# A change to a kernel

A Trainium2 kernel in Tile. Each change is traced through the code before it is run; then its result is given, and at the end why.

## The inputs

From the reference program:

~~~python
kernel_name = 'mk_flamingo_gated_d1_seqx_r4_ec1fc5'
~~~

The reference program's inputs, by name, type and shape:

~~~text
x: float32 [32, 256, 256]
ctx_1024: float32 [32, 77, 256]
g_xattn: float32 [1]
g_ffn: float32 [1]
L0_xattn_ln_g: float32 [256]
L0_xattn_ln_b: float32 [256]
L0_xattn_w_in: float32 [1024, 256]
L0_xattn_wp_w1: float32 [128, 256]
L0_xattn_wp_b1: float32 [128]
L0_xattn_wp_ln_g: float32 [128]
L0_xattn_wp_ln_b: float32 [128]
L0_xattn_wp_w2: float32 [3, 128]
L0_xattn_wp_b2: float32 [3]
L0_xattn_w_out: float32 [256, 1024]
L0_xattn_b_out: float32 [256]
L0_ffn_Wq: float32 [256, 256]
L0_ffn_Wk: float32 [256, 256]
L0_ffn_Wv: float32 [256, 256]
L0_ffn_Wo: float32 [256, 256]
L0_ffn_Wff: float32 [256, 256]
~~~

## The kernel

This version passes the check below.

~~~python
from contextlib import ExitStack
import concourse.bass as bass
import concourse.tile as tile
from concourse import mybir
from concourse.masks import make_identity
from concourse._compat import with_exitstack
F32 = mybir.dt.float32
AF = mybir.ActivationFunctionType
ALU = mybir.AluOpType
AX = mybir.AxisListType
PSUM = bass.MemoryType.PSUM
P = 128
H = 8
HF = 16
EPS = 1e-5
TINY = 1e-24
class InOrder:
    def __init__(self, tc, engine):
        self._tc, self._engine = tc, engine
    def __getattr__(self, name):
        method = getattr(self._engine, name)
        return lambda *args, **kw: self._tc.keep_in_program_order(method(*args, **kw))
@with_exitstack
def gated_block_kernel(
    ctx: ExitStack,
    tc: tile.TileContext,
    x: bass.AP,
    cx: bass.AP,
    g_xattn: bass.AP,
    g_ffn: bass.AP,
    ln_g: bass.AP,
    ln_b: bass.AP,
    w_in: bass.AP,
    wp_w1: bass.AP,
    wp_b1: bass.AP,
    wp_ln_g: bass.AP,
    wp_ln_b: bass.AP,
    wp_w2: bass.AP,
    wp_b2: bass.AP,
    w_out: bass.AP,
    b_out: bass.AP,
    Wq: bass.AP,
    Wk: bass.AP,
    Wv: bass.AP,
    Wo: bass.AP,
    Wff: bass.AP,
    out: bass.AP,
):
    nc = tc.nc
    B, S, D = x.shape
    M = cx.shape[1]
    NT = S // P
    NTOK = B * S
    NCTX = B * M
    GB = 4
    HD = H * P
    const = ctx.enter_context(tc.tile_pool(name="const", bufs=1))
    pa = ctx.enter_context(tc.tile_pool(name="pa", bufs=2))
    sw = ctx.enter_context(tc.tile_pool(name="sw", bufs=1))
    ps = ctx.enter_context(tc.tile_pool(name="ps", bufs=3, space=PSUM))
    ps_s = ctx.enter_context(tc.tile_pool(name="ps_s", bufs=2, space=PSUM))
    ps_z = ctx.enter_context(tc.tile_pool(name="ps_z", bufs=1, space=PSUM))
    pe, act, dve, pool = (
        InOrder(tc, e) for e in (nc.tensor, nc.scalar, nc.vector, nc.gpsimd)
    )
    x_v = x.rearrange("b (p t) d -> p b t d", t=NT)
    o_v = out.rearrange("b (p t) d -> p b t d", t=NT)
    c_v = cx.rearrange("b m d -> (b m) d")
    ident = const.tile([P, P], F32, name="ident")
    make_identity(nc, ident)
    ones = const.tile([P, P], F32, name="ones")
    dve.memset(ones, 1.0)
    nhalf = const.tile([P, 16], F32, name="nhalf")
    dve.memset(nhalf, -0.5)
    nquart = const.tile([P, H], F32, name="nquart")
    dve.memset(nquart, -0.25)
    phalf = const.tile([H, 1], F32, name="phalf")
    dve.memset(phalf, 0.5)
    gcol = const.tile([P, 2], F32, name="gcol")
    bcol = const.tile([P, 2], F32, name="bcol")
    with nc.allow_non_contiguous_dma(reason="256 values, once"):
        act.dma_start(out=gcol, in_=ln_g.rearrange("(c p) -> p c", p=P))
        act.dma_start(out=bcol, in_=ln_b.rearrange("(c p) -> p c", p=P))
    gates = const.tile([P, 2], F32, name="gates")
    act.dma_start(out=gates[:, 0:1], in_=g_xattn.partition_broadcast(P))
    act.dma_start(out=gates[:, 1:2], in_=g_ffn.partition_broadcast(P))
    winT = const.tile([P, 2, HD], F32, name="winT")
    woutT = const.tile([P, H, D], F32, name="woutT")
    ffw = {}
    for name in ("q", "k", "v"):
        ffw[name] = const.tile([P, 2, D], F32, name=f"w_{name}")
    w_of = const.tile([P, 2, 2 * D], F32, name="w_of")
    kT_all = const.tile([P, 2, NCTX], F32, name="kT_all")
    mv_x = const.tile([P, B * NT, 2], F32, name="mv_x")
    rstd_x = const.tile([P, B * NT], F32, name="rstd_x")
    nmr_x = const.tile([P, B * NT], F32, name="nmr_x")
    aw = const.tile([P, 2, H], F32, name="aw")
    tg = const.tile([P, 2], F32, name="tg")
    def rsqrt_of(r, v):
        rows, n = v.shape
        pool.tensor_tensor(r, v, nhalf[0:rows, 0:n], ALU.pow)
    def rsqrt(src, v, n, tag, rows=P, least=None):
        r = src.tile([rows, n], F32, tag=tag, name=tag)
        if least is None:
            pool.tensor_scalar(r, v, EPS, None, ALU.add)
        else:
            pool.tensor_scalar(r, v, least, None, ALU.max)
        rsqrt_of(r, r)
        return r
    def mm_tile():
        return ps.tile([P, 512], F32, tag="mm", name="mm")
    def head_stats(src, rows, n, tag):
        st = pa.tile([rows, n, 6], F32, tag=f"{tag}st", name=f"{tag}st")
        for i in range(n):
            dve.bn_stats(st[:, i, :], src(i))
        t = pa.tile([rows, 4, n], F32, tag=f"{tag}t", name=f"{tag}t")
        s, d, m2, n2 = (t[:, i, :] for i in range(4))
        dve.tensor_tensor(s, st[:, :, 1], st[:, :, 4], ALU.add)
        dve.tensor_tensor(d, st[:, :, 1], st[:, :, 4], ALU.subtract)
        dve.tensor_tensor(m2, st[:, :, 2], st[:, :, 5], ALU.add)
        dve.scalar_tensor_tensor(d, d, P / 4.0, d, ALU.mult, ALU.mult)
        dve.scalar_tensor_tensor(s, s, P / 4.0, s, ALU.mult, ALU.mult)
        dve.tensor_tensor(m2, m2, d, ALU.add)
        dve.tensor_tensor(n2, m2, s, ALU.add)
        dve.tensor_scalar(d, m2, P - 1.0, None, ALU.add)
        dve.reciprocal(d, d)
        return m2, n2, d
    def transpose_in(src):
        pt = mm_tile()
        for t in range(NT):
            for c in range(2):
                pe.transpose(
                    pt[:, c * S + t * P : c * S + (t + 1) * P],
                    src[:, t, c * P : (c + 1) * P],
                    ident,
                )
        return pt
    fvx = []
    nrx = const.tile([P, 4, 2 * H], F32, name="nrx")
    kept = [{} for _ in range(B)]
    given = set()
    def run(b, stage, *which):
        key = (b, stage.__name__, which)
        if key not in given:
            given.add(key)
            stage(b, *which)
    def load_x(b):
        xt = pa.tile([P, NT, D], F32, tag="x", name="x", bufs=8)
        nc.sync.dma_start(out=xt, in_=x_v[:, b])
        return xt
    def load_queries(b):
        kept[b]["x"] = load_x(b)
    def norm_inputs(b):
        xn = pa.tile([P, NT, D], F32, tag="xn", name="xn", bufs=1)
        for t in range(NT):
            i = b * NT + t
            pool.tensor_scalar(
                xn[:, t, :], kept[b]["x"][:, t, :], mv_x[:, i, 0:1], rstd_x[:, i : i + 1],
                ALU.subtract, ALU.mult,
            )
        kept[b]["xn"] = xn
    def transpose_inputs(b):
        k = kept[b]
        pt = transpose_in(k["xn"])
        xT = pa.tile([P, 2, S], F32, tag="xTc", name="xTc", bufs=1)
        for c in range(2):
            act.activation(
                xT[:, c, :], pt[:, c * S : (c + 1) * S], AF.Identity,
                bias=bcol[:, c : c + 1], scale=gcol[:, c : c + 1],
            )
        k["xTc"] = xT
    def halves_due(b):
        def least(b):
            return 2 * ((min(b, B - 1) * M + M - 1) // P + 1)
        return max(least(b), (least(b) + least(b + 1) + 1) // 2) if b >= 0 else 0
    def key_features(b):
        for half in range(halves_due(b - 1), halves_due(b)):
            i, hh = half // 2, half % 2
            rows = min(P, NCTX - i * P)
            if not fvx:
                for tag in ("wA", "wB"):
                    t = sw.tile([P, 2, HD], F32, tag=tag, name="fvx")
                    fvx.extend(t[:, j, :] for j in range(2))
            fv = fvx[i % 4][0:rows]
            pf = mm_tile()
            for c in range(2):
                pe.matmul(
                    pf[0:rows, :], lhsT=kT_all[:, c, i * P : i * P + rows],
                    rhs=winT[:, c, hh * 512 : (hh + 1) * 512],
                    start=(c == 0), stop=(c == 1),
                )
            act.copy(fv[:, hh * 512 : (hh + 1) * 512], pf[0:rows, :])
    def measure_keys(b):
        for i in range(halves_due(b - 1) // 2, halves_due(b) // 2):
            rows = min(P, NCTX - i * P)
            fv = fvx[i % 4][0:rows]
            nr = nrx[0:rows, i % 4, :]
            m2, n2, rt = head_stats(lambda h: fv[:, h * P : (h + 1) * P], rows, H, "k")
            pool.tensor_tensor(nr[:, 0:H], n2, nquart[0:rows], ALU.pow)
            dve.scalar_tensor_tensor(nr[:, H : 2 * H], m2, P - 1.0, rt, ALU.min, ALU.mult)
    def align_keys(b):
        k = kept[b]
        k["fv"] = sw.tile([P, 4, D], F32, tag="ct", name="fv", bufs=2).rearrange(
            "p a d -> p (a d)"
        )[0:M]
        k["nr"] = pa.tile([M, 2 * H], F32, tag="nr", name="nr")
        at = 0
        while at < M:
            i, row = divmod(b * M + at, P)
            n = min(P - row, M - at)
            nc.sync.dma_start(out=k["fv"][at : at + n], in_=fvx[i % 4][row : row + n])
            nc.sync.dma_start(out=k["nr"][at : at + n], in_=nrx[row : row + n, i % 4, :])
            at += n
    MA = 64
    MR = M - MA
    SL = MA + 32
    def weigh_keys(b):
        k = kept[b]
        k["dk"] = pa.tile([M, H // 2, 2, SL], F32, tag="dk", name="dk", bufs=1)
        pool.tensor_tensor(k["nr"], k["nr"], aw[0:M].rearrange("p w h -> p (w h)"), ALU.mult)
    def scale_keys(b):
        k = kept[b]
        dve.tensor_tensor(
            k["dk"],
            eyes.unsqueeze(1).to_broadcast([M, H // 2, 2, SL]),
            k["nr"][:, 0:H].rearrange("m (g i) -> m g i", i=2).unsqueeze(3).to_broadcast(
                [M, H // 2, 2, SL]
            ),
            ALU.mult,
        )
        for i in range(2):
            dve.tensor_copy(
                k["dk"][:, :, i, M + 16 * i], k["nr"][:, H + i : 2 * H : 2]
            )
    def transpose_keys(b, hh):
        k = kept[b]
        if hh == 0:
            k["fvT"] = pa.tile([P, H, SL], F32, tag="fvT", name="fvT", bufs=2)
        pt = mm_tile()
        for i in range(4):
            h = hh * 4 + i
            pe.matmul(
                pt[:, i * SL : (i + 1) * SL], lhsT=k["fv"][:, h * P : (h + 1) * P],
                rhs=k["dk"][:, h // 2, h % 2, :], start=True, stop=True,
            )
        out = k["fvT"][:, hh * 4 : hh * 4 + 4, :].rearrange("p h m -> p (h m)")
        (act.copy if hh == 0 else dve.tensor_copy)(out, pt[:, 0 : 4 * SL])
    def paired(pt, k, pair, rhs):
        for c in range(2):
            for i in range(2):
                h = 4 * pair + 2 * c + i
                pe.matmul(
                    pt[MA * i : MA * (i + 1), c * S : (c + 1) * S],
                    lhsT=k["fvT"][:, h, 0:MA], rhs=rhs[:, h, :], start=True, stop=True,
                )
    def key_outputs(b, pair):
        k = kept[b]
        if "vw" not in k:
            k["vw"] = pa.tile([P, 5, D], F32, tag="vw", name="vw", bufs=2)
        pg = mm_tile()
        if pair < 2:
            paired(pg, k, pair, woutT)
            out = k["vw"][:, 2 * pair : 2 * pair + 2, :].rearrange("p g c -> p (g c)")
            (act.copy if pair == 0 else dve.tensor_copy)(out, pg)
            return
        for i in (1, 0):
            for j in range(4):
                n = 32 if i else MR + 1
                pe.matmul(
                    pg[32 * j : 32 * j + n, 0:D], lhsT=k["fvT"][:, 2 * j + i, MA : MA + n],
                    rhs=woutT[:, 2 * j + i, :], start=(i == 1), stop=(i == 0),
                )
        dve.tensor_tensor(k["vw"][:, 4, :], pg[:, 0:D], bias_t, ALU.add)
    def query_ratios(b):
        k = kept[b]
        k["s"] = pa.tile([P, 5, S], F32, tag="s", name="s", bufs=1)
        k["pr"] = mm_tile()
        for t in range(NT):
            pe.matmul(
                k["pr"][:, t * P : (t + 1) * P], lhsT=qrps[t].rearrange("p h w -> p (h w)"),
                rhs=ident, start=(t == 0), stop=False,
            )
    def query_scores(b, pair):
        k = kept[b]
        if pair < 2:
            pg = mm_tile()
            paired(pg, k, pair, k["fqT"])
            out = k["s"][:, 2 * pair : 2 * pair + 2, :].rearrange("p g q -> p (g q)")
            (act.copy if pair == 0 else dve.tensor_copy)(out, pg)
            return
        pg = k.pop("pr")
        for i in range(2):
            for j in range(4):
                n = MR + 16 * i
                pe.matmul(
                    pg[32 * j : 32 * j + n, 0:S], lhsT=k["fvT"][:, 2 * j + i, MA : MA + n],
                    rhs=k["fqT"][:, 2 * j + i, :], start=False, stop=(i == 1),
                )
        act.copy(k["s"][:, 4, :], pg[:, 0:S])
    def query_features(b, t, hh):
        k = kept[b]
        if hh == 0:
            k["fq", t] = pa.tile([P, HD], F32, tag="fq", name="fq", bufs=2)
        fq = k["fq", t]
        pf = mm_tile()
        for c in range(2):
            pe.matmul(
                pf, lhsT=k["xTc"][:, c, t * P : (t + 1) * P],
                rhs=winT[:, c, hh * 512 : (hh + 1) * 512],
                start=(c == 0), stop=(c == 1),
            )
        if hh == 0:
            act.copy(fq[:, 0:512], pf)
        else:
            dve.tensor_copy(fq[:, 512:1024], pf)
    def scale_queries(b, t):
        k = kept[b]
        fq = k["fq", t]
        m2, n2, rt = head_stats(lambda h: fq[:, h * P : (h + 1) * P], P, H, "q")
        rq = pa.tile([P, H], F32, tag="rq", name="rq")
        rsqrt_of(rq, n2)
        fq_h = fq.rearrange("p (h d) -> p h d", d=P)
        pool.tensor_tensor(
            fq_h, fq_h, rq.unsqueeze(2).to_broadcast([P, H, P]), ALU.mult
        )
        dve.scalar_tensor_tensor(
            qrps[t][:, :, MR], m2, P - 1.0, rt, ALU.min, ALU.mult
        )
    def transpose_queries(b, t, hh):
        k = kept[b]
        if (t, hh) == (0, 0):
            k["fqT"] = pa.tile([P, H, S], F32, tag="fqT", name="fqT", bufs=1)
        pt = mm_tile()
        for i in range(4):
            h = hh * 4 + i
            pe.transpose(
                pt[:, i * P : (i + 1) * P], k["fq", t][:, h * P : (h + 1) * P], ident
            )
        out = k["fqT"][:, hh * 4 : hh * 4 + 4, t * P : (t + 1) * P]
        src = pt.rearrange("p (h q) -> p h q", q=P)
        (dve.tensor_copy if hh else act.copy)(out, src)
    def attend(b, t):
        k = kept[b]
        po = mm_tile()
        for c in range(5):
            pe.matmul(
                po[:, 0:D], lhsT=k["s"][:, c, t * P : (t + 1) * P], rhs=k["vw"][:, c, :],
                start=(c == 0), stop=(c == 4),
            )
        dve.scalar_tensor_tensor(
            k["x"][:, t, :], po[:, 0:D], tg[:, 0:1], k["x"][:, t, :], ALU.mult, ALU.add
        )
    def ff_stats(b, t):
        k = kept[b]
        st = pa.tile([P, 6], F32, tag="st2", name="st2", bufs=4)
        mv = pa.tile([P, 2], F32, tag="mv2", name="mv2", bufs=4)
        dve.bn_stats(st, k["x"][:, t, :])
        dve.bn_aggr(mv, st)
        k["mv", t] = mv
        k["rs", t] = rsqrt(pa, mv[:, 1:2], 1, "rs2")
    def ff_norm(b, t):
        k = kept[b]
        if t == 0:
            k["xf"] = pa.tile([P, NT, D], F32, tag="xf", name="xf", bufs=1)
        dve.tensor_scalar(
            k["xf"][:, t, :], k["x"][:, t, :], k["mv", t][:, 0:1], k["rs", t][:, 0:1],
            ALU.subtract, ALU.mult,
        )
    def ff_transpose(b):
        k = kept[b]
        pt = transpose_in(k["xf"])
        xT = pa.tile([P, 2, S], F32, tag="xT", name="xT", bufs=1)
        act.copy(xT.rearrange("p c s -> p (c s)"), pt)
        k["xT"] = xT
    def ff_project(b, which):
        k = kept[b]
        xT = k["xT"]
        pp = mm_tile()
        for co in range(2):
            for c in range(2):
                pe.matmul(
                    pp[:, co * S : (co + 1) * S],
                    lhsT=ffw[which][:, c, co * P : (co + 1) * P],
                    rhs=xT[:, c, :],
                    start=(c == 0),
                    stop=(c == 1),
                )
        if which == "k":
            kT = pa.tile([P, 2, S], F32, tag="kTf", name="kTf", bufs=1)
            act.copy(kT.rearrange("p c s -> p (c s)"), pp)
            k["kTf"] = kT
        else:
            q2 = pa.tile([P, 2, 2, S], F32, tag="q2", name="q2", bufs=1)
            for i in range(2):
                act.mul(q2[:, i].rearrange("p c s -> p (c s)"), pp, par16[:, i : i + 1])
            k["q2"] = q2
    def ff_values(b):
        k = kept[b]
        pp = mm_tile()
        for t in range(NT):
            for c in range(2):
                pe.matmul(
                    pp[:, t * D : (t + 1) * D], lhsT=k["xT"][:, c, t * P : (t + 1) * P],
                    rhs=ffw["v"][:, c, :], start=(c == 0), stop=(c == 1),
                )
        v = pa.tile([P, NT, D], F32, tag="v", name="v", bufs=1)
        act.copy(v.rearrange("p t d -> p (t d)"), pp)
        k["v"] = v
    def scores(b, u):
        k = kept[b]
        g, kt = u // 2, u % 2
        sc = [ps_s.tile([P, 2, 2, S], F32, tag="sc", name="sc") for _ in range(2)]
        for j in range(4):
            rows = slice(32 * j, 32 * j + 32)
            pe.matmul(
                sc[j // 2][:, j % 2, :, :],
                lhsT=k["kTf"][rows, g, kt * P : (kt + 1) * P],
                rhs=k["q2"][rows, :, g, :],
                start=True,
                stop=True,
            )
        for jp in range(2):
            nm = pa.tile([P, 2, 2], F32, tag="nm", name="nm", bufs=4)
            dve.tensor_reduce(nm, sc[jp], AX.X, ALU.max, negate=True)
            k["sc", u, jp] = sc[jp], nm
        k["sums", u] = pa.tile([P, 4, 2], F32, tag="sums", name="sums")
    def exponents(b, u, jp):
        k = kept[b]
        sc, nm = k.pop(("sc", u, jp))
        e = pa.tile([P, 2, 2, S], F32, tag="e", name="e", bufs=5)
        for j in range(2):
            for i in range(2):
                act.activation(
                    e[:, j, i, :], sc[:, j, i, :], AF.Exp, bias=nm[:, j, i : i + 1],
                    accum_out=k["sums", u][:, 2 * jp + j, i : i + 1],
                )
        k["e", u, jp] = e
    def scale_values(b, u):
        k = kept[b]
        g, kt = u // 2, u % 2
        sums = k.pop(("sums", u))
        dve.reciprocal(sums, sums)
        dve.tensor_tensor(
            vzs[u % 2][:, :, 0:4:3, :],
            k["v"][:, kt, g * P : (g + 1) * P].rearrange("p (j i d) -> p j i d", i=2, d=16),
            sums.unsqueeze(3).to_broadcast([P, 4, 2, 16]),
            ALU.mult,
        )
    def mix_values(b, u):
        k = kept[b]
        g, kt = u // 2, u % 2
        if u == 0:
            k["zp"] = ps_z.tile([P, 2, S], F32, tag="zp", name="zp")
        es = [k.pop(("e", u, jp)) for jp in range(2)]
        for i in range(2):
            for j in range(4):
                pe.matmul(
                    k["zp"][32 * j : 32 * j + 32, g, :],
                    lhsT=vzs[u % 2][:, j, 2 * i : 2 * i + 2, :].rearrange("p i d -> p (i d)"),
                    rhs=es[j // 2][:, j % 2, i, :],
                    start=(i == 0 and kt == 0),
                    stop=(i == 1 and kt == NT - 1),
                )
        if u == 3:
            zT = pa.tile([P, 2, S], F32, tag="zT", name="zT", bufs=1)
            dve.tensor_copy(zT, k.pop("zp"))
            k["zT"] = zT
    def ff_out(b, t):
        k = kept[b]
        pu = mm_tile()
        for c in range(2):
            pe.matmul(
                pu, lhsT=k["zT"][:, c, t * P : (t + 1) * P], rhs=w_of[:, c, :],
                start=(c == 0), stop=(c == 1),
            )
        if t == 0:
            k["nn"] = pa.tile([P, 2, NT], F32, tag="nn", name="nn")
            k["u"] = pa.tile([P, NT, D], F32, tag="u", name="u")
        ge = pa.tile([P, D], F32, tag="ge", name="ge")
        act.activation(
            ge, pu[:, 0:D], AF.Square, accum_out=k["nn"][:, 0, t : t + 1]
        )
        dve.tensor_copy(k["u"][:, t, :], pu[:, D : 2 * D])
    def ff_norm_first(b):
        k = kept[b]
        k["i1"] = rsqrt(pa, k["nn"][:, 0, :], NT, "i1", least=TINY)
        for t in range(NT):
            ge = pa.tile([P, D], F32, tag="ge", name="ge")
            act.activation(
                ge, k["u"][:, t, :], AF.Square, scale=k["i1"][:, t : t + 1],
                accum_out=k["nn"][:, 1, t : t + 1],
            )
    def ff_norm_second(b):
        k = kept[b]
        i2 = rsqrt(pa, k["nn"][:, 1, :], NT, "i2", least=TINY)
        pool.tensor_tensor(i2, i2, k["i1"], ALU.mult)
        k["i2"] = i2
    def ff_gelu(b):
        k = kept[b]
        u, i2 = k["u"], k["i2"]
        for t in range(NT):
            act.activation(u[:, t, :], u[:, t, :], AF.Gelu, scale=i2[:, t : t + 1])
    def warm_exponentials(b):
        dry = pa.tile([1, 1], F32, tag="dry", name="dry")
        act.activation(dry, ones[0:1, 0:1], AF.Exp)
    def ff_add(b):
        u = kept[b]["u"]
        dve.scalar_tensor_tensor(kept[b]["x"], u, tg[:, 1:2], kept[b]["x"], ALU.mult, ALU.add)
        nc.sync.dma_start(out=o_v[:, b], in_=kept[b]["x"])
        kept[b] = None
    xs = {}
    NG = B // 2
    def load_group(g):
        for b in (2 * g, 2 * g + 1):
            xs[b] = load_x(b)
    w_in_n = sw.tile([P, H, D], F32, tag="wA", name="w_in_n")
    w_out_n = sw.tile([P, 2, HD], F32, tag="wB", name="w_out_n")
    def load_w_in(i):
        nc.sync.dma_start(
            out=w_in_n[:, 4 * i : 4 * i + 4, :],
            in_=w_in.rearrange("(h d) k -> d h k", d=P)[:, 4 * i : 4 * i + 4, :],
        )
    def load_w_out():
        nc.sync.dma_start(out=w_out_n, in_=w_out.rearrange("(c p) e -> p c e", p=P))
    wf_n = sw.tile([P, 2, D], F32, name="wf_n")
    def load_ff(*pairs):
        for w_t, w in pairs:
            nc.sync.dma_start(out=w_t, in_=w.rearrange("(c p) o -> p c o", p=P))
    cts = {}
    def load_ctx(g):
        ct = sw.tile([P, 4, D], F32, tag="ct", name="ct", bufs=2)
        n = min(4, NCTX // P - 4 * g)
        if n > 0:
            nc.sync.dma_start(
                out=ct[:, 0:n, :],
                in_=c_v[4 * g * P : (4 * g + n) * P].rearrange("(t p) d -> p t d", p=P),
            )
        if n < 4:
            nc.sync.dma_start(out=ct[0 : NCTX % P, n, :], in_=c_v[(4 * g + n) * P : NCTX])
        cts[g] = ct
    load_group(0)
    load_group(1)
    load_group(2)
    load_w_in(0)
    load_group(3)
    load_w_in(1)
    load_ctx(0)
    load_w_out()
    load_ctx(1)
    grow = sw.tile([P, D], F32, name="grow")
    nc.sync.dma_start(out=grow, in_=ln_g.partition_broadcast(P))
    w1_n = sw.tile([P, D], F32, name="w1_n")
    nc.sync.dma_start(out=w1_n, in_=wp_w1)
    w2_n = sw.tile([3, P], F32, name="w2_n")
    nc.sync.dma_start(out=w2_n, in_=wp_w2)
    b1_r = sw.tile([1, P], F32, name="b1_r")
    nc.sync.dma_start(out=b1_r, in_=wp_b1.unsqueeze(0))
    b2_r = sw.tile([1, 3], F32, name="b2_r")
    nc.sync.dma_start(out=b2_r, in_=wp_b2.unsqueeze(0))
    bo_n = sw.tile([1, D], F32, name="bo_n")
    nc.sync.dma_start(out=bo_n, in_=b_out.unsqueeze(0))
    wpg = sw.tile([H, P], F32, name="wpg")
    nc.sync.dma_start(out=wpg, in_=wp_ln_g.partition_broadcast(H))
    wpb = sw.tile([H, P], F32, name="wpb")
    nc.sync.dma_start(out=wpb, in_=wp_ln_b.partition_broadcast(H))
    xns = []
    for i in range(5):
        xn = sw.tile([P, D + 1], F32, name=f"xna{i}")
        pool.memset(xn[:, D : D + 1], 1.0)
        xns.append(xn)
    gram = ps_s.tile([P, 2, 2, S], F32, tag="sc", name="sc").rearrange("p c i s -> p c (i s)")
    def x_stats(g):
        for k in range(4 * g, 4 * g + 4):
            st = sw.tile([P, 6], F32, tag="st", name="st", bufs=4)
            dve.bn_stats(st, xs[k // NT][:, k % NT, :])
            dve.bn_aggr(mv_x[:, k, :], st)
    def x_scales(g):
        cols = slice(4 * g, 4 * g + 4)
        r = rstd_x[:, cols]
        pool.tensor_scalar(r, mv_x[:, cols, 1], 1.0 + EPS, EPS * EPS, ALU.mult, ALU.add)
        rsqrt_of(r, r)
        nm = nmr_x[:, cols]
        pool.tensor_scalar(nm, mv_x[:, cols, 0], -1.0, None, ALU.mult)
        pool.tensor_tensor(nm, nm, r, ALU.mult)
    def x_norm(k):
        act.activation(
            xns[k % 5][:, 0:D], xs[k // NT][:, k % NT, :], AF.Identity,
            bias=nmr_x[:, k : k + 1], scale=rstd_x[:, k : k + 1],
        )
    def x_gram(k):
        xn = xns[k % 5]
        for c in range(2):
            pe.matmul(
                gram[:, c, 0 : D + 1 - c * P],
                lhsT=xn[:, c * P : (c + 1) * P],
                rhs=xn[:, c * P : D + 1],
                start=(k == 0),
                stop=(k == B * NT - 1),
            )
    mvs = {}
    ksum = sw.tile([P, 2, 5], F32, name="ksum")
    def ctx_parts(g):
        return [(t, min(P, NCTX - (4 * g + t) * P)) for t in range(4) if (4 * g + t) * P < NCTX]
    def ctx_stats(g):
        ct = cts[g]
        mv = sw.tile([P, 4, 2], F32, tag="mvc", name="mvc", bufs=2)
        r = sw.tile([P, 4], F32, tag="rc", name="rc", bufs=2)
        parts = ctx_parts(g)
        if parts[-1][1] < P:
            dve.memset(mv, 1.0)
        for t, rows in parts:
            st = sw.tile([P, 6], F32, tag="st", name="st", bufs=4)
            dve.bn_stats(st[0:rows], ct[0:rows, t, :])
            dve.bn_aggr(mv[0:rows, t, :], st[0:rows])
        pool.tensor_scalar(r, mv[:, :, 1], EPS, None, ALU.add)
        rsqrt_of(r, r)
        mvs[g] = mv, r
    def ctx_norm(g):
        ct = cts[g]
        mv, r = mvs[g]
        for t, rows in ctx_parts(g):
            (dve if t < 2 else pool).tensor_scalar(
                ct[0:rows, t, :], ct[0:rows, t, :], mv[0:rows, t, 0:1], r[0:rows, t : t + 1],
                ALU.subtract, ALU.mult,
            )
    def ctx_transpose(g, c):
        pt = mm_tile()
        n = 0
        for t, rows in ctx_parts(g):
            pe.transpose(
                pt[:, t * P : t * P + rows], cts[g][0:rows, t, c * P : (c + 1) * P],
                ident[0:rows, 0:rows],
            )
            n += rows
        act.activation(
            kT_all[:, c, 4 * g * P : 4 * g * P + n], pt[:, 0:n], AF.Identity,
            bias=bcol[:, c : c + 1], scale=gcol[:, c : c + 1],
            accum_out=ksum[:, c, g : g + 1],
        )
    def transpose_w_in(c, hh):
        pt = mm_tile()
        for i in range(4):
            pe.transpose(
                pt[:, i * P : (i + 1) * P], w_in_n[:, hh * 4 + i, c * P : (c + 1) * P], ident
            )
        act.copy(winT[:, c, hh * 512 : (hh + 1) * 512], pt)
    def transpose_w_out(hp):
        pt = mm_tile()
        for i in range(4):
            h, c = hp * 2 + i // 2, i % 2
            pe.transpose(
                pt[:, i * P : (i + 1) * P], w_out_n[:, c, h * P : (h + 1) * P], ident
            )
        act.copy(woutT[:, hp * 2 : hp * 2 + 2, :].rearrange("p h c -> p (h c)"), pt)
    w1T = sw.tile([P, 2, P], F32, name="w1T")
    w2T = sw.tile([P, 3], F32, name="w2T")
    def transpose_predictor():
        pt = mm_tile()
        for c in range(2):
            pe.transpose(pt[:, c * P : (c + 1) * P], w1_n[:, c * P : (c + 1) * P], ident)
        pe.transpose(pt[:, 2 * P : 2 * P + 3], w2_n, ident[0:3, 0:3])
        act.copy(w1T.rearrange("p c o -> p (c o)"), pt[:, 0 : 2 * P])
        act.copy(w2T, pt[:, 2 * P : 2 * P + 3])
    woT = sw.tile([P, 2, D], F32, name="woT")
    def transpose_wo():
        pt = mm_tile()
        for c in range(2):
            for co in range(2):
                pe.transpose(
                    pt[:, c * D + co * P : c * D + (co + 1) * P],
                    w_of[:, co, c * P : (c + 1) * P],
                    ident,
                )
        act.copy(woT.rearrange("p c o -> p (c o)"), pt)
    def multiply_wo_wff():
        pt = mm_tile()
        for co in range(2):
            for c in range(2):
                pe.matmul(
                    pt[:, co * D : (co + 1) * D],
                    lhsT=woT[:, c, co * P : (co + 1) * P],
                    rhs=wf_n[:, c, :],
                    start=(c == 0),
                    stop=(c == 1),
                )
        dve.tensor_copy(w_of[:, :, D : 2 * D], pt.rearrange("p (c o) -> p c o", c=2))
    wcs = []
    def centre_w_in(c):
        if c == 0:
            wcs.append(sw.tile([P, 2, HD], F32, tag="wB", name="wc"))
        wm = sw.tile([P, H], F32, tag="wm", name="wm", bufs=2)
        winT_h = winT[:, c, :].rearrange("p (h d) -> p h d", d=P)
        dve.tensor_reduce(wm, winT_h, AX.X, ALU.add)
        dve.tensor_scalar(wm, wm, 1.0 / P, None, ALU.mult)
        pool.tensor_tensor(
            wcs[0][:, c, :].rearrange("p (h d) -> p h d", d=P),
            winT_h,
            wm.unsqueeze(2).to_broadcast([P, H, P]),
            ALU.subtract,
        )
    bias_t = const.tile([P, D], F32, name="bias_t")
    def gate():
        act.activation(tg, gates, AF.Tanh)
    def lay_out_bias():
        pt = mm_tile()
        pe.matmul(pt[0:32, 0:D], lhsT=sel, rhs=bo_n, start=True, stop=True)
        dve.tensor_copy(bias_t[0:32, :], pt[0:32, 0:D])
    par = const.tile([P, 2], F32, name="par")
    par16 = const.tile([P, 2], F32, name="par16")
    qrps, vzs = [], []
    for i in range(2):
        qrps.append(const.tile([P, H, 16], F32, name=f"qrp{i}"))
        vzs.append(const.tile([P, 4, 4, 16], F32, name=f"vz{i}"))
    eyes = const.tile([M, 2, SL], F32, name="eyes")
    offd = sw.tile([P, P], F32, name="offd")
    sel = sw.tile([1, 32], F32, name="sel")
    def set_constants():
        dve.memset(sel, 0.0)
        dve.memset(sel[:, MR + 1 : MR + 2], 1.0)
        pool.memset(par[:, 0:1], 0.0)
        pool.memset(par[:, 1:2], 1.0)
        for j in range(4):
            pool.memset(par[32 * j : 32 * j + 16, 0:1], 1.0)
            pool.memset(par[32 * j : 32 * j + 16, 1:2], 0.0)
        pool.tensor_scalar(par16, par, 1.0 / 16.0, None, ALU.mult)
        for qrp in qrps:
            pool.memset(qrp, 0.0)
            pool.memset(qrp[:, 0, MR + 1 : MR + 2], 1.0)
        pool.memset(bias_t, 0.0)
        pool.memset(eyes, 0.0)
        for i in range(2):
            pool.tensor_copy(eyes[:, i, 0:MA], ident[0:M, 0:MA])
            pool.tensor_copy(
                eyes[:, i, MA + 16 * i : MA + 16 * i + MR], ident[0:M, MA:M]
            )
        for vz in vzs:
            pool.memset(vz, 0.0)
        dve.tensor_scalar(offd, ident, -1.0, 1.0, ALU.mult, ALU.add)
    set_constants()
    between = {
        1: [(transpose_w_in, 0, 0), (transpose_w_in, 1, 0), (load_ff, (w_of[:, :, 0:D], Wo))],
        2: [(ctx_stats, 0), (transpose_w_in, 0, 1), (transpose_w_in, 1, 1)],
        3: [(ctx_norm, 0), (transpose_w_out, 0), (transpose_w_out, 1)],
        4: [(ctx_stats, 1), (transpose_w_out, 2), (transpose_w_out, 3)],
        5: [(ctx_norm, 1), (ctx_transpose, 0, 0), (ctx_transpose, 0, 1), (load_ctx, 2)],
        6: [(centre_w_in, 0), (load_ff, (wf_n, Wff))],
        7: [(ctx_transpose, 1, 0), (ctx_transpose, 1, 1), (load_ctx, 3), (ctx_stats, 2)],
        8: [(ctx_norm, 2), (transpose_wo,)],
        9: [(ctx_stats, 3), (transpose_predictor,)],
        10: [(ctx_norm, 3), (ctx_transpose, 2, 0), (ctx_transpose, 2, 1), (load_ctx, 4)],
        11: [(centre_w_in, 1), (multiply_wo_wff,)],
        12: [
            (ctx_transpose, 3, 0), (ctx_transpose, 3, 1), (ctx_stats, 4),
            (load_ff, *((ffw[n], w) for n, w in zip("qkv", (Wq, Wk, Wv)))),
        ],
        13: [(ctx_norm, 4), (gate,)],
        14: [(ctx_transpose, 4, 0), (ctx_transpose, 4, 1), (lay_out_bias,)],
    }
    for g in range(-2, NG):
        if g + 2 < NG:
            x_stats(g + 2)
            x_scales(g + 2)
        if g == -1:
            for k in range(3):
                x_norm(k)
        if g < 0:
            continue
        extra = between.get(g, [])
        for i in range(4):
            k = 4 * g + i
            if k + 3 < B * NT:
                x_norm(k + 3)
            x_gram(k)
            if i < len(extra):
                stage, *which = extra[i]
                stage(*which)
        if g + 4 < NG:
            load_group(g + 4)
        elif g + 4 < NG + 2:
            for b in (2 * (g + 4 - NG), 2 * (g + 4 - NG) + 1):
                run(b, load_queries)
        if g == NG - 2:
            run(0, norm_inputs)
    wc = wcs[0]
    sums_x = sw.tile([P, 2], F32, name="sums_x")
    for c in range(2):
        dve.tensor_copy(sums_x[:, c : c + 1], gram[:, c, D - c * P : D - c * P + 1])
    lb = sw.tile([P, 2, 2], F32, name="lb")
    gx = sw.tile([P, 2], F32, name="gx")
    dve.tensor_tensor(gx, sums_x, gcol, ALU.mult)
    dve.scalar_tensor_tensor(lb[:, :, 0], bcol, NTOK / 2.0, gx, ALU.mult, ALU.add)
    dve.tensor_copy(lb[:, :, 1], bcol)
    bl = sw.tile([P, 2, 2], F32, name="bl")
    dve.tensor_copy(bl[:, :, 0], bcol)
    dve.tensor_copy(bl[:, :, 1], lb[:, :, 0])
    pt = mm_tile()
    for c in range(2):
        pe.transpose(pt[0:2, c * P : (c + 1) * P], lb[:, c, :], ident)
        pe.transpose(pt[0:2, D + c * P : D + (c + 1) * P], bl[:, c, :], ident)
    lbT = sw.tile([2, 2 * D], F32, name="lbT")
    dve.tensor_copy(lbT, pt[0:2, :])
    gs = sw.tile([P, 2, D], F32, name="gs")
    for c in range(2):
        dve.scalar_tensor_tensor(
            gs[:, c, c * P : D], gram[:, c, 0 : D - c * P], gcol[:, c : c + 1],
            grow[:, c * P : D], ALU.mult, ALU.mult,
        )
    run(0, transpose_inputs)
    run(1, norm_inputs)
    pt = mm_tile()
    for c in range(2):
        pe.matmul(
            pt[:, c * D + c * P : (c + 1) * D], lhsT=lbT[:, c * P : (c + 1) * P],
            rhs=lbT[:, D + c * P : 2 * D], start=True, stop=True,
        )
    for c in range(2):
        dve.tensor_tensor(
            gs[:, c, c * P : D], gs[:, c, c * P : D], pt[:, c * D + c * P : (c + 1) * D], ALU.add
        )
    qk = sw.tile([P, 2, 2], F32, name="qk")
    dve.scalar_tensor_tensor(qk[:, :, 0], gx, 1.0 / NTOK, bcol, ALU.mult, ALU.add)
    dve.tensor_reduce(qk[:, :, 1], ksum, AX.X, ALU.add)
    dve.tensor_scalar(qk[:, :, 1], qk[:, :, 1], 1.0 / NCTX, None, ALU.mult)
    run(0, query_features, 0, 0)
    pt = mm_tile()
    pe.transpose(pt[:, 0:P], gs[:, 0, P:D], ident)
    act.copy(gs[:, 1, 0:P], pt[:, 0:P])
    pt = mm_tile()
    for h in range(H):
        for c in range(2):
            pe.matmul(
                pt[:, 2 * h : 2 * h + 2],
                lhsT=winT[:, c, h * P : (h + 1) * P],
                rhs=qk[:, c, :],
                start=(c == 0),
                stop=(c == 1),
            )
    feat = sw.tile([P, 2, H], F32, name="feat")
    dve.tensor_copy(feat, pt[:, 0 : 2 * H].rearrange("p (h w) -> p w h", w=2))
    y = sw.tile([P, 2, HD], F32, tag="wA", name="y")
    def correlate(co, hh):
        cs = slice(hh * 512, (hh + 1) * 512)
        pt = mm_tile()
        for c in range(2):
            pe.matmul(
                pt, lhsT=gs[:, c, co * P : (co + 1) * P], rhs=wc[:, c, cs],
                start=(c == 0), stop=(c == 1),
            )
        if co == 0:
            dve.tensor_copy(y[:, co, cs], pt)
        else:
            act.copy(y[:, co, cs], pt)
    correlate(0, 0)
    pt = mm_tile()
    for c in range(2):
        pe.matmul(
            pt[0:H, 0:P], lhsT=feat[:, c, :], rhs=w1T[:, c, :], start=(c == 0), stop=False
        )
    pe.matmul(pt[0:H, 0:P], lhsT=ones[0:1, 0:H], rhs=b1_r, start=False, stop=True)
    h1 = sw.tile([H, P], F32, name="h1")
    dve.tensor_copy(h1, pt[0:H, 0:P])
    sth = sw.tile([H, 6], F32, name="sth")
    mvh = sw.tile([H, 2], F32, name="mvh")
    dve.bn_stats(sth, h1)
    dve.bn_aggr(mvh, sth)
    rh = rsqrt(sw, mvh[:, 1:2], 1, "rh", rows=H)
    correlate(1, 0)
    correlate(0, 1)
    dve.tensor_scalar(h1, h1, mvh[:, 0:1], rh[:, 0:1], ALU.subtract, ALU.mult)
    dve.tensor_tensor(h1, h1, wpg, ALU.mult)
    dve.tensor_tensor(h1, h1, wpb, ALU.add)
    dve.tensor_scalar(h1, h1, 0.0, None, ALU.max)
    run(0, query_features, 0, 1)
    correlate(1, 1)
    pt = mm_tile()
    pe.transpose(pt[:, 0:H], h1, ident[0:H, 0:H])
    h1T = sw.tile([P, H], F32, name="h1T")
    dve.tensor_copy(h1T, pt[:, 0:H])
    fcs = sw.tile([P, H], F32, name="fcs")
    def square_up(hh):
        pt = mm_tile()
        for i in range(4):
            hs = slice((hh * 4 + i) * P, (hh * 4 + i + 1) * P)
            for c in range(2):
                pe.matmul(
                    pt[:, i * P : (i + 1) * P], lhsT=wc[:, c, hs], rhs=y[:, c, hs],
                    start=(c == 0), stop=(c == 1),
                )
        fc = sw.tile([P, 4, P], F32, tag="fc", name="fc", bufs=2)
        dve.scalar_tensor_tensor(
            fc,
            pt.rearrange("p (h d) -> p h d", d=P),
            1.0 / NTOK,
            offd.unsqueeze(1).to_broadcast([P, 4, P]),
            ALU.mult,
            ALU.mult,
        )
        for i in range(4):
            act.activation(
                fc[:, i, :], fc[:, i, :], AF.Square,
                accum_out=fcs[:, hh * 4 + i : hh * 4 + i + 1],
            )
    run(0, scale_queries, 0)
    square_up(0)
    run(0, query_features, 1, 0)
    pt = mm_tile()
    pe.matmul(pt[0:H, 0:3], lhsT=h1T, rhs=w2T, start=True, stop=False)
    pe.matmul(pt[0:H, 0:3], lhsT=ones[0:1, 0:H], rhs=b2_r, start=False, stop=True)
    lg = sw.tile([H, 3], F32, name="lg")
    dve.tensor_copy(lg, pt[0:H, 0:3])
    lm = sw.tile([H, 1], F32, name="lm")
    dve.tensor_reduce(lm, lg, AX.X, ALU.max, negate=True)
    square_up(1)
    lsum = sw.tile([H, 1], F32, name="lsum")
    act.activation(lg, lg, AF.Exp, bias=lm, accum_out=lsum)
    dve.reciprocal(lsum, lsum)
    dve.tensor_scalar(lg, lg, lsum[:, 0:1], None, ALU.mult)
    run(0, query_features, 1, 1)
    pt = mm_tile()
    pe.matmul(pt[0:H, 0:1], lhsT=fcs, rhs=ones[:, 0:1], start=True, stop=True)
    ds = sw.tile([H, 1], F32, name="ds")
    dve.tensor_copy(ds, pt[0:H, 0:1])
    pool.tensor_tensor(ds, ds, phalf, ALU.pow)
    act.activation(ds, ds, AF.Exp, scale=-5.0 / (P * P))
    run(0, key_features)
    run(0, measure_keys)
    run(0, align_keys)
    hw = sw.tile([H, 1], F32, name="hw")
    dve.scalar_tensor_tensor(hw, lg[:, 1:2], ds[:, 0:1], lg[:, 0:1], ALU.mult, ALU.add)
    pool.tensor_tensor(hw, hw, phalf, ALU.pow)
    dg = sw.tile([H, 2, H], F32, name="dg")
    dve.tensor_scalar(dg[:, 0, :], ident[0:H, 0:H], hw[:, 0:1], None, ALU.mult)
    dve.tensor_scalar(dg[:, 1, :], ident[0:H, 0:H], lg[:, 2:3], 4.0, ALU.mult, ALU.mult)
    run(0, scale_queries, 1)
    run(0, transpose_queries, 0, 0)
    run(0, transpose_queries, 0, 1)
    pt = mm_tile()
    pe.matmul(
        pt[:, 0 : 2 * H], lhsT=ones[0:H, :], rhs=dg.rearrange("p w h -> p (w h)"),
        start=True, stop=True,
    )
    dve.tensor_copy(aw.rearrange("p w h -> p (w h)"), pt[:, 0 : 2 * H])
    run(0, weigh_keys)
    run(0, scale_keys)
    run(1, transpose_inputs)
    run(1, query_features, 0, 0)
    run(1, query_features, 0, 1)
    run(0, transpose_queries, 1, 0)
    run(0, transpose_queries, 1, 1)
    run(0, transpose_keys, 0)
    run(0, transpose_keys, 1)
    run(1, key_features)
    run(0, query_ratios)
    for pair in range(3):
        run(0, query_scores, pair)
    for pair in range(3):
        run(0, key_outputs, pair)
    run(1, measure_keys)
    run(1, align_keys)
    run(0, attend, 0)
    run(0, ff_stats, 0)
    run(0, ff_norm, 0)
    run(1, query_features, 1, 0)
    run(0, attend, 1)
    run(0, ff_stats, 1)
    run(0, ff_norm, 1)
    run(1, query_features, 1, 1)
    run(1, weigh_keys)
    run(1, scale_keys)
    run(1, scale_queries, 0)
    run(1, scale_queries, 1)
    run(0, ff_transpose)
    run(0, ff_project, "k")
    run(0, ff_project, "q")
    run(0, ff_values)
    cycle = [
        (4, load_queries),
        (-1, mix_values, 3),
        (0, scores, 0),
        (2, transpose_inputs),
        (0, exponents, 0, 0),
        (-1, ff_out, 0),
        (0, exponents, 0, 1),
        (-1, ff_out, 1),
        (1, transpose_queries, 1, 0),
        (1, transpose_queries, 1, 1),
        (2, query_features, 0, 0),
        (1, query_ratios),
        (0, scale_values, 0),
        (-1, ff_norm_first),
        (-1, ff_norm_second),
        (0, scores, 1),
        (1, query_scores, 0),
        (0, exponents, 1, 0),
        (1, query_scores, 1),
        (1, query_scores, 2),
        (0, exponents, 1, 1),
        (0, mix_values, 0),
        (2, measure_keys),
        (2, align_keys),
        (2, query_features, 0, 1),
        (0, scale_values, 1),
        (3, key_features),
        (2, weigh_keys),
        (0, scores, 2),
        (0, exponents, 2, 0),
        (0, mix_values, 1),
        (2, scale_keys),
        (1, attend, 0),
        (1, ff_stats, 0),
        (2, scale_queries, 0),
        (1, attend, 1),
        (0, exponents, 2, 1),
        (-1, ff_gelu),
        (2, warm_exponentials),
        (1, ff_norm, 0),
        (1, ff_stats, 1),
        (0, scale_values, 2),
        (2, query_features, 1, 0),
        (2, query_features, 1, 1),
        (1, ff_norm, 1),
        (3, norm_inputs),
        (2, transpose_keys, 0),
        (2, transpose_keys, 1),
        (0, scores, 3),
        (0, mix_values, 2),
        (2, key_outputs, 2),
        (2, key_outputs, 0),
        (2, key_outputs, 1),
        (1, ff_transpose),
        (2, transpose_queries, 0, 0),
        (0, exponents, 3, 0),
        (2, transpose_queries, 0, 1),
        (2, scale_queries, 1),
        (1, ff_project, "k"),
        (0, exponents, 3, 1),
        (1, ff_project, "q"),
        (1, ff_values),
        (0, scale_values, 3),
        (-1, ff_add),
    ]
    for n in range(-4, B + 1):
        for ahead, stage, *which in cycle:
            if 0 <= n + ahead < B:
                run(n + ahead, stage, *which)
_INS = [
    "x", "ctx_1024", "g_xattn", "g_ffn",
    "L0_xattn_ln_g", "L0_xattn_ln_b", "L0_xattn_w_in",
    "L0_xattn_wp_w1", "L0_xattn_wp_b1", "L0_xattn_wp_ln_g", "L0_xattn_wp_ln_b",
    "L0_xattn_wp_w2", "L0_xattn_wp_b2", "L0_xattn_w_out", "L0_xattn_b_out",
    "L0_ffn_Wq", "L0_ffn_Wk", "L0_ffn_Wv", "L0_ffn_Wo", "L0_ffn_Wff",
]
_OUTS = [((32, 256, 256), "float32")]
def kernel(**inputs):
    import numpy as _np
    import concourse.bacc as _bacc
    import concourse.tile as _tile
    from concourse import mybir as _mybir
    from concourse.bass_utils import run_bass_kernel_spmd as _run
    nc = _bacc.Bacc("TRN2", target_bir_lowering=False, num_devices=1)
    arrays, args = {}, []
    for name in _INS:
        a = _np.ascontiguousarray(inputs[name])
        arrays[f"in_{name}_dram"] = a
        args.append(nc.dram_tensor(f"in_{name}_dram", a.shape, _mybir.dt.from_np(a.dtype), kind="ExternalInput").ap())
    for i, (shape, dtype) in enumerate(_OUTS):
        dt = _mybir.dt.from_np(_np.dtype(dtype))
        args.append(nc.dram_tensor(f"out_{i}_dram", shape, dt, kind="ExternalOutput").ap())
    with _tile.TileContext(nc) as tc:
        gated_block_kernel(tc, *args)
    r = _run(nc, [arrays], core_ids=[0])
    got = tuple(r.results[0][f"out_{i}_dram"] for i in range(len(_OUTS)))
    return got[0]
~~~

## The check

Each version is built for the chip and then run in the instruction-level simulator with its race detector on. The run must end, and the outputs must be finite and agree with the reference within bounds. A version can fail by a data race, a semaphore race, a deadlock, NaN or inf, wrong values, a read of memory that it has not written, or a refusal by the build. The simulator fills memory that was never written with NaN and refuses most reads of bytes that still belong to an earlier tile. Tile gives a tile its slot at its first write; tiles of one tag take their slots in the order in which the code first writes them, while other ready work may be reordered; a deadlock over slots is found when the kernel is built.

## Change 1, to the kernel above

~~~diff
--- before.py
+++ after.py
@@ -151,7 +151,7 @@
     def load_queries(b):
         kept[b]["x"] = load_x(b)
     def norm_inputs(b):
-        xn = pa.tile([P, NT, D], F32, tag="xn", name="xn", bufs=1)
+        xn = sw.tile([P, NT, D], F32, tag="wf_n", name="xn")
         for t in range(NT):
             i = b * NT + t
             pool.tensor_scalar(
@@ -159,16 +159,29 @@
                 ALU.subtract, ALU.mult,
             )
         kept[b]["xn"] = xn
-    def transpose_inputs(b):
-        k = kept[b]
-        pt = transpose_in(k["xn"])
-        xT = pa.tile([P, 2, S], F32, tag="xTc", name="xTc", bufs=1)
+    def move_blocks(out, src, n):
+        for i in range(4):
+            for j in range(4):
+                nc.sync.dma_start(
+                    out=out[32 * j : 32 * j + 32, :, 32 * i : 32 * i + 32],
+                    in_=src[32 * i : 32 * i + 32, :].rearrange("p (n j b) -> p n j b", j=4, b=32)[
+                        :, :, j, :
+                    ],
+                )
+    def turn_inputs(b):
+        k = kept[b]
+        xb = sw.tile([P, NT, D], F32, tag="woT", name="xb")
+        dve.transpose(xb.rearrange("p t d -> p (t d)"), k["xn"].rearrange("p t d -> p (t d)"))
+        k["xTc"] = pa.tile([P, 2, S], F32, tag="xTc", name="xTc", bufs=1)
+        for t in range(NT):
+            move_blocks(k["xTc"][:, :, t * P : (t + 1) * P], xb[:, t, :], 2)
+    def scale_inputs(b):
+        xT = kept[b]["xTc"]
         for c in range(2):
             act.activation(
-                xT[:, c, :], pt[:, c * S : (c + 1) * S], AF.Identity,
+                xT[:, c, :], xT[:, c, :], AF.Identity,
                 bias=bcol[:, c : c + 1], scale=gcol[:, c : c + 1],
             )
-        k["xTc"] = xT
     def halves_due(b):
         def least(b):
             return 2 * ((min(b, B - 1) * M + M - 1) // P + 1)
@@ -326,19 +339,13 @@
         dve.scalar_tensor_tensor(
             qrps[t][:, :, MR], m2, P - 1.0, rt, ALU.min, ALU.mult
         )
-    def transpose_queries(b, t, hh):
-        k = kept[b]
-        if (t, hh) == (0, 0):
+    def turn_queries(b, t):
+        k = kept[b]
+        if t == 0:
             k["fqT"] = pa.tile([P, H, S], F32, tag="fqT", name="fqT", bufs=1)
-        pt = mm_tile()
-        for i in range(4):
-            h = hh * 4 + i
-            pe.transpose(
-                pt[:, i * P : (i + 1) * P], k["fq", t][:, h * P : (h + 1) * P], ident
-            )
-        out = k["fqT"][:, hh * 4 : hh * 4 + 4, t * P : (t + 1) * P]
-        src = pt.rearrange("p (h q) -> p h q", q=P)
-        (dve.tensor_copy if hh else act.copy)(out, src)
+        fb = pa.tile([P, HD], F32, tag="fb", name="fb", bufs=1)
+        dve.transpose(fb, k["fq", t])
+        move_blocks(k["fqT"][:, :, t * P : (t + 1) * P], fb, H)
     def attend(b, t):
         k = kept[b]
         po = mm_tile()
@@ -522,7 +529,7 @@
         )
     def load_w_out():
         nc.sync.dma_start(out=w_out_n, in_=w_out.rearrange("(c p) e -> p c e", p=P))
-    wf_n = sw.tile([P, 2, D], F32, name="wf_n")
+    wf_n = sw.tile([P, 2, D], F32, tag="wf_n", name="wf_n")
     def load_ff(*pairs):
         for w_t, w in pairs:
             nc.sync.dma_start(out=w_t, in_=w.rearrange("(c p) o -> p c o", p=P))
@@ -661,7 +668,7 @@
         pe.transpose(pt[:, 2 * P : 2 * P + 3], w2_n, ident[0:3, 0:3])
         act.copy(w1T.rearrange("p c o -> p (c o)"), pt[:, 0 : 2 * P])
         act.copy(w2T, pt[:, 2 * P : 2 * P + 3])
-    woT = sw.tile([P, 2, D], F32, name="woT")
+    woT = sw.tile([P, 2, D], F32, tag="woT", name="woT")
     def transpose_wo():
         pt = mm_tile()
         for c in range(2):
@@ -781,6 +788,8 @@
                 run(b, load_queries)
         if g == NG - 2:
             run(0, norm_inputs)
+            run(0, turn_inputs)
+            run(0, scale_inputs)
     wc = wcs[0]
     sums_x = sw.tile([P, 2], F32, name="sums_x")
     for c in range(2):
@@ -805,7 +814,6 @@
             gs[:, c, c * P : D], gram[:, c, 0 : D - c * P], gcol[:, c : c + 1],
             grow[:, c * P : D], ALU.mult, ALU.mult,
         )
-    run(0, transpose_inputs)
     run(1, norm_inputs)
     pt = mm_tile()
     for c in range(2):
@@ -922,6 +930,7 @@
     dve.tensor_copy(ds, pt[0:H, 0:1])
     pool.tensor_tensor(ds, ds, phalf, ALU.pow)
     act.activation(ds, ds, AF.Exp, scale=-5.0 / (P * P))
+    run(1, turn_inputs)
     run(0, key_features)
     run(0, measure_keys)
     run(0, align_keys)
@@ -931,9 +940,8 @@
     dg = sw.tile([H, 2, H], F32, name="dg")
     dve.tensor_scalar(dg[:, 0, :], ident[0:H, 0:H], hw[:, 0:1], None, ALU.mult)
     dve.tensor_scalar(dg[:, 1, :], ident[0:H, 0:H], lg[:, 2:3], 4.0, ALU.mult, ALU.mult)
-    run(0, scale_queries, 1)
-    run(0, transpose_queries, 0, 0)
-    run(0, transpose_queries, 0, 1)
+    run(1, scale_inputs)
+    run(0, turn_queries, 0)
     pt = mm_tile()
     pe.matmul(
         pt[:, 0 : 2 * H], lhsT=ones[0:H, :], rhs=dg.rearrange("p w h -> p (w h)"),
@@ -942,19 +950,18 @@
     dve.tensor_copy(aw.rearrange("p w h -> p (w h)"), pt[:, 0 : 2 * H])
     run(0, weigh_keys)
     run(0, scale_keys)
-    run(1, transpose_inputs)
+    run(0, scale_queries, 1)
     run(1, query_features, 0, 0)
-    run(1, query_features, 0, 1)
-    run(0, transpose_queries, 1, 0)
-    run(0, transpose_queries, 1, 1)
     run(0, transpose_keys, 0)
     run(0, transpose_keys, 1)
+    run(1, query_features, 0, 1)
+    for pair in (2, 0, 1):
+        run(0, key_outputs, pair)
     run(1, key_features)
+    run(0, turn_queries, 1)
     run(0, query_ratios)
     for pair in range(3):
         run(0, query_scores, pair)
-    for pair in range(3):
-        run(0, key_outputs, pair)
     run(1, measure_keys)
     run(1, align_keys)
     run(0, attend, 0)
@@ -977,14 +984,13 @@
         (4, load_queries),
         (-1, mix_values, 3),
         (0, scores, 0),
-        (2, transpose_inputs),
+        (1, turn_queries, 1),
         (0, exponents, 0, 0),
         (-1, ff_out, 0),
+        (-1, ff_out, 1),
         (0, exponents, 0, 1),
-        (-1, ff_out, 1),
-        (1, transpose_queries, 1, 0),
-        (1, transpose_queries, 1, 1),
         (2, query_features, 0, 0),
+        (2, query_features, 0, 1),
         (1, query_ratios),
         (0, scale_values, 0),
         (-1, ff_norm_first),
@@ -996,19 +1002,20 @@
         (1, query_scores, 2),
         (0, exponents, 1, 1),
         (0, mix_values, 0),
+        (2, scale_queries, 0),
+        (2, query_features, 1, 0),
+        (2, query_features, 1, 1),
+        (0, scale_values, 1),
         (2, measure_keys),
         (2, align_keys),
-        (2, query_features, 0, 1),
-        (0, scale_values, 1),
-        (3, key_features),
+        (3, norm_inputs),
         (2, weigh_keys),
         (0, scores, 2),
         (0, exponents, 2, 0),
         (0, mix_values, 1),
-        (2, scale_keys),
         (1, attend, 0),
         (1, ff_stats, 0),
-        (2, scale_queries, 0),
+        (2, scale_keys),
         (1, attend, 1),
         (0, exponents, 2, 1),
         (-1, ff_gelu),
@@ -1016,10 +1023,9 @@
         (1, ff_norm, 0),
         (1, ff_stats, 1),
         (0, scale_values, 2),
-        (2, query_features, 1, 0),
-        (2, query_features, 1, 1),
+        (3, key_features),
         (1, ff_norm, 1),
-        (3, norm_inputs),
+        (2, scale_queries, 1),
         (2, transpose_keys, 0),
         (2, transpose_keys, 1),
         (0, scores, 3),
@@ -1027,17 +1033,17 @@
         (2, key_outputs, 2),
         (2, key_outputs, 0),
         (2, key_outputs, 1),
+        (2, turn_queries, 0),
+        (3, turn_inputs),
         (1, ff_transpose),
-        (2, transpose_queries, 0, 0),
         (0, exponents, 3, 0),
-        (2, transpose_queries, 0, 1),
-        (2, scale_queries, 1),
         (1, ff_project, "k"),
         (0, exponents, 3, 1),
         (1, ff_project, "q"),
         (1, ff_values),
         (0, scale_values, 3),
         (-1, ff_add),
+        (3, scale_inputs),
     ]
     for n in range(-4, B + 1):
         for ahead, stage, *which in cycle:
~~~

### Trace

1. The diff, hunk by hunk.
- `norm_inputs`: `xn` moves from `pa` to `sw`, tag "wf_n", one slot of 2048 B.
- `move_blocks`: 16 DMAs on `nc.sync`, each a 32-partition block.
- `turn_inputs`/`scale_inputs` replace `transpose_inputs`: `xb` takes `sw` tag "woT", `xTc` is written by DMA and then scaled in place on ScalarE.
- `turn_queries` replaces `transpose_queries`: new `pa` tag "fb", 4096 B; `fqT` is written by DMA.
- `wf_n` and `woT` get explicit tags.
- Prologue: `turn_inputs`, `scale_inputs`, `turn_queries` are placed; `scale_queries(0,1)`, `transpose_keys(0)` and `key_outputs(0)` move.
- `cycle`: new stages, and several old ones in a new order.

2. Do the block moves give a true transpose? The Trainium skill's VectorE page says that the DVE transpose is a grid of independently transposed 32×32 blocks, in SBUF. So `fb[32i+a, 32m+c] = fq[32i+c, 32m+a]`. With column 32m = 128n + 32j, `move_blocks` puts `src[32i+a, n, j, c]` at `out[32j+a, n, 32i+c]`, which is `fq[32i+c, 128n+32j+a]`: feature on partitions, token on the free axis. Trips: i=j=0 copies the corner; i=1, j=2 takes partitions 32–63 to 64–95, columns 32–63; i=j=3 takes 96–127 to 96–127. For `fb`, 1024 = 8·4·32 and the output slice is [128, 8, 128]. For `xb[:, t, :]`, 256 = 2·4·32 and the slice is [128, 2, 128]. Each side is [32, n, 32] with 128-byte runs and partitions in dim 0. The sixteen blocks cover the whole slice without overlap, so no byte is left unwritten.

3. Operands. `dve.transpose` reads and writes F32 SBUF tiles of [128, 512] and [128, 1024], both multiples of 32, from partition 0. The DMAs stay within SBUF. The in-place `act.activation(xT[:, c, :], xT[:, c, :], ...)` uses identical addresses and [P,1] bias and scale. Formerly gamma and beta were applied after the transpose, per feature partition; they still are. No illegal operand appears.

4. Do the borrowed slots still hold live weights? `wf_n` is loaded at g=6, and `woT` is written at g=8. Both are last read by `multiply_wo_wff` at g=11. `norm_inputs(0)` and `turn_inputs(0)` come at `g == NG - 2`, 14 with NG=16, after that group's extras. So xn(0) and xb(0) follow the last readers, and Tile makes them wait for the releases. The suspicion ends at g=11.

5. The slot chain of `xn`, `xb`, `xTc`, one slot each. xn(1) follows `turn_inputs(0)`; `turn_inputs(1)` stands after `query_features(0,1,1)`, the last reader of xTc(0). At n=-1, `norm_inputs(2)` follows `turn_inputs(1)`, then `turn_inputs(2)` and `scale_inputs(2)` close the trip. At n=0, `query_features(2, ...)` reads xTc(2) in four calls, all before `(3, turn_inputs)` writes xTc(3). A middle trip n=10 repeats this with 12 and 13; the last b=31 is turned at n=28 and read at n=29. No new tile waits on a later reader.

6. Does `fb`/`fqT`/`fq` form a cycle of waits on the in-order DVE? In the prologue `scale_queries(0,0)`, `turn_queries(0,0)`, `scale_queries(0,1)`, `turn_queries(0,1)` appear in that order, and `query_ratios(0)` follows. fq(1,0) takes fq(0,0)'s slot after `turn_queries(0,0)`; fq(1,1) comes after `turn_queries(0,1)`. At n=-1 `turn_queries(1,0)` starts fqT(1), after `query_scores(0,*)` in the prologue. At n=0 `turn_queries(1,1)` needs fb free of the earlier 16 DMAs, which wait on the `dve.transpose` into fb and on finished scores. `query_scores(1,*)` then reads fqT(1), and `turn_queries(2,0)` starts fqT(2) later in the same trip. All waits point backwards.

7. `fq` in the cycle: `query_features(2,0,0)` follows `turn_queries(1,0)` of the preceding trip; `query_features(2,1,0)` follows `turn_queries(1,1)` of this one. `scale_queries(2,0)` and `(2,1)` overwrite `qrps`, but both stand after `query_ratios(1)`, which reads them. `turn_queries(2,0)` follows `scale_queries(2,0)`, so normalised features are moved.

8. Unordered DMAs: the skill's DMA page says that only the completion semaphore orders dependent DMAs. Here sixteen writers touch disjoint bytes, and Tile tracks each as an accessor of `xTc`, `fqT`, `xb` or `fb`; the ScalarE scale, the matmuls and the next transpose wait for them. All 16 issue on the sync queue; `align_keys` and `ff_add` DMAs behind them are delayed, but none feeds the earlier ones.

9. Key ordering. `key_features(3)` at n still follows `measure_keys(2)` and `align_keys(2)`, which read the four-entry `fvx` ring. `transpose_keys(2)` still follows `scale_keys(2)`. Prologue `key_outputs(0)` in order (2, 0, 1) follows both halves of fvT(0) and precedes `attend(0,0)`; `lay_out_bias` ran at g=14. `query_ratios` holds one "mm" slot while scores 0 and 1 take two, and nothing else draws from that ring before score 2 pops `pr`: three slots suffice.

10. Space, since `fb` adds 4096 B and `xn` gives back 2048. M is `cx.shape[1]`, 77. const: 53888 B, `kT_all` 19712 of it. pa: x 16384, e 20480, vw 10240, fq 8192, fqT 8192, fvT 6144, s 5120, fb 4096, q2 4096, u 4096, dk 3072, seven tags of 2048 bytes (xTc, xf, xT, kTf, v, zT, ge) 14336, small tags 2240: 106688. sw: wA, wB and ct 24576, fc 4096, xna 5280, lbT, gs, wf_n and woT 8192, the rest 8352: 50496. The sum is 211072 against about 208 KiB. It fits by some 1.7 KB.

11. Weighing. The riskiest new access is the in-trip DMA write of `fqT` from the single `fb`, followed by score reads; it is closed by `(1, turn_queries, 1)` standing before `query_ratios` and scores, with Tile waiting on all sixteen DMAs. The narrow space sum is the remaining uncertainty. The forecast is a pass.

Verdict before the run: it passes the check (chance of passing: 85 in 100).

### Result

The version passed the check.

## Why change 1 passed

A near version deadlocked:

~~~text
DeadlockException: Deadlock detected!
Tile x_3402 (needed by I-3403, InstDMACopy from kernel.py::149) is waiting for a slot of tag 'x' (without tag= or offset=, a tile's tag is its name) of pool 'pa' (bufs=8); all of that tag's slots are held by x_1651, x_2051, x_2509, x_2967, x_878, x_880, x_915, x_917.
Tile xTc_1021 (needed by I-1022, InstDMACopy from kernel.py::165) is waiting for a slot of tag 'xTc' (without tag= or offset=, a tile's tag is its name) of pool 'pa' (bufs=1); all of that tag's slots are held by xTc_951.
If the tiles on a line above must be live at the same time, raise bufs= for their tag or give some of them another tag.
[cut]
~~~

From that version to this one:

~~~diff
--- before.py
+++ after.py
@@ -816,6 +816,4 @@
         )
     run(1, norm_inputs)
-    run(1, turn_inputs)
-    run(1, scale_inputs)
     pt = mm_tile()
     for c in range(2):
@@ -933,4 +931,5 @@
     pool.tensor_tensor(ds, ds, phalf, ALU.pow)
     act.activation(ds, ds, AF.Exp, scale=-5.0 / (P * P))
+    run(1, turn_inputs)
     run(0, key_features)
     run(0, measure_keys)
@@ -942,4 +941,5 @@
     dve.tensor_scalar(dg[:, 0, :], ident[0:H, 0:H], hw[:, 0:1], None, ALU.mult)
     dve.tensor_scalar(dg[:, 1, :], ident[0:H, 0:H], lg[:, 2:3], 4.0, ALU.mult, ALU.mult)
+    run(1, scale_inputs)
     run(0, turn_queries, 0)
     pt = mm_tile()
~~~

The likeliest place to break was the single `xTc` slot. `k["xTc"] = pa.tile([P, 2, S], F32, tag="xTc", name="xTc", bufs=1)` is first written by the block moves in `turn_inputs`, so xTc(1) needs xTc(0) released, and xTc(0) is read last by `run(0, query_features, 1, 1)`.

The near version ran `turn_inputs` and `scale_inputs` for 1 directly after `run(1, norm_inputs)`, before all four `query_features` calls of 0. Its message fits: xTc_1021, needed by a DMA copy, waits for the slot held by xTc_951, likely xTc(1) behind xTc(0). The later reads of xTc(0) sit behind work that depends on the waiting tile; likely the link is the in-order ScalarE, where `scale_inputs(1)` precedes `act.copy(gs[:, 1, 0:P], pt[:, 0:P])`; `correlate(0, 0)` reads that copy, and it stands on the in-order TensorE before the last three `query_features` calls of 0. The x_3402 line is likely a consequence: its eight slots never free once the pipeline stops.

The passing version puts `run(1, turn_inputs)` after `run(0, query_features, 1, 1)`, and `run(1, scale_inputs)` later still. In the cycle the same order holds: the four `(2, query_features, ...)` entries precede `(3, turn_inputs)`. The rule, that a one-slot tag's next tile waits for the release of the earlier one, comes from the message and Tile's slot allocation.

On a chip. No chip run of this version is shown, and a pass in the simulator leaves that open.

The trace in hindsight. Step 5 decided it: it names `query_features(0,1,1)` as the last reader of xTc(0) and places `turn_inputs(1)` after it, exactly the order the near version lacked. Step 9's "nothing else draws from that ring before score 2 pops `pr`" holds in the prologue and in the cycle: between `query_ratios` and the third `query_scores` no entry draws an "mm" tile beyond the two that it counts, so three slots suffice. Step 10's narrow sum takes M as 77, the second dimension of `ctx_1024`, and the passing build settles that the space fits.

To carry over. When a one-slot tile's first write is moved earlier or given to a new stage, check that every reader of the previous tile is issued before it, or at least does not sit behind work that depends on the waiting tile, in the prologue as well as in the cycle, especially where in-order engines carry both.
